# A change to a kernel

A Trainium2 kernel in raw Bass. Each change is traced through the code before it is run; then its result is given, and at the end why.

## The kernel

This version passes the check below. Parts that the changes do not touch are left out, as marked.

~~~python
from contextlib import ExitStack
import concourse.bass as bass
from concourse import mybir
F32 = mybir.dt.float32
I32 = mybir.dt.int32
U32 = mybir.dt.uint32
U8 = mybir.dt.uint8
ALU = mybir.AluOpType
ACT = mybir.ActivationFunctionType
AX_X = mybir.AxisListType.X
P = 128
BIG = 1e30
LN_EPS = 1e-5
SOFTMAX_EPS = 1e-16
NEG_SLOPE = 0.2
RSQRT_MAGIC = float(0x5F3759DF)
NEWTON_STEPS = 3
STAGE2_LINKS = 6
INV_SQRT_LINKS = 4 + 3 * NEWTON_STEPS
CHUNKS = 16
HOME = 32
UNIT = 4
SPREAD = 24
OVER = SPREAD - UNIT
SLOTS = HOME + OVER
HOMES = P // HOME
G_RING = 16
HALF = 8
A_RING = 8
GROUP = 4
ACC_RING = 4
UNROLL = 5
def gat_moe_kernel(nc, x, src, dst, W, att_src, att_dst, gnn_bias, router_w, w1, b1, w2, b2, out):
    N, D = x.shape
    E = src.shape[0]
    H, C = att_src.shape
    NX = router_w.shape[0]
    TILES = -(-N // P)
    FULL = N // P
    LAST = N - FULL * P
    EC = E // CHUNKS
    BLK = P - 3
    KB = EC // BLK
    NB = E // BLK
    NS = TILES * HOMES
# ... lines 46 to 48 left out
    BANK = 512 // (UNIT * H)
    MAX_PLACE = (ACC_RING - 1) * 2 * BANK + HOME // UNIT - 1
    assert MAX_PLACE < 128 and UNIT == 4 and BANK == 16
    ROW = D + H
    node_table = nc.dram_tensor("node_table", [TILES * P, ROW], F32).ap()
    edge_rows = nc.dram_tensor("edge_rows", [CHUNKS, KB, P, D], F32).ap()
    agg_table = nc.dram_tensor("agg_table", [TILES, P, 2 * H * P], F32).ap()
    with ExitStack() as ctx:
        def sb(name, shape, dt=F32):
            return ctx.enter_context(nc.sbuf_tensor(name, shape, dt))
        def sem(name):
            return ctx.enter_context(nc.semaphore(name))
        x_all = sb("x_all", [P, TILES, D])
        W_sb = sb("W_sb", [P, 2, H * C])
        expert_w = sb("expert_w", [P, 2, NX * 2 * D])
# ... lines 64 to 66 left out
        lo_hotT = [expert_w[:, 0, (1 + j) * HALF * P:(1 + j) * HALF * P + HALF * BLK] for j in range(2)]
        hi_picked = expert_w[0:BLK, 1, 0:HALF * TILES * H].rearrange("p (c n) -> p c n", c=HALF)
        hi_hot = expert_w[0:BLK, 1, 2048:2048 + HALF * TILES].rearrange("p (c n) -> p c n", c=HALF)
        reach_junk = expert_w[:, 1, 2560:2560 + NB]
        first_home_bc = expert_w[:, 1, 3072:3072 + NB]
        last_home_bc = expert_w[:, 1, 3584:3584 + NB]
        alpha = sb("alpha", [BLK, NB, H])
        dst_f = sb("dst_f", [BLK, NB])
        dst_rel = sb("dst_rel", [BLK, NB])
# ... lines 76 to 80 left out
        node_ids = sb("node_ids", [P, TILES * P])
        ident = sb("ident", [P, P])
        first_i = sb("first_i", [1, NB], I32)
        last_i = sb("last_i", [1, NB], I32)
# ... lines 85 to 87 left out
        home_f = sb("home_f", [1, NB])
# ... lines 89 to 95 left out
        ones_row = sb("ones_row", [1, P])
# ... lines 97 to 100 left out
        va = sb("va", [P, 2, 2 * H])
# ... lines 102 to 107 left out
        SC = EC + 2
        work = sb("work", [P, 5 * SC])
        edges_i = work[0:2 * CHUNKS, 0:EC].bitcast(I32)
        edges_f = work[0:2 * CHUNKS, SC:SC + EC]
        att_bc = work[:, 2 * SC:2 * SC + 2 * H * C].rearrange("p (a n) -> p a n", a=2)
        att_junk = work[:, 2 * SC + 2 * H * C:2 * SC + 2 * H * C + C]
        ids_i = work[:, 4 * SC:4 * SC + TILES * P // 2].bitcast(I32)
        o = 2 * SC + 2 * H * C + C
        row_tmp = work[0:1, o:o + NB].bitcast(I32)
        first_f = work[0:1, o + NB:o + 2 * NB]
        last_home_f = work[0:1, o + 2 * NB:o + 3 * NB]
        extra_sum = work[0:1, o + 3 * NB:o + 4 * NB + 1]
        assert o + 4 * NB + 1 <= 4 * SC
        extra_f = chain_rows[0:1, 0:NB]
        buf_E = work[:, 0:EC]
        buf_keep = work[:, SC:SC + EC + 1]
        buf_reset = work[:, 2 * SC:2 * SC + EC + 1]
        buf_F = work[:, 3 * SC:3 * SC + EC]
        buf_B = work[:, 4 * SC:4 * SC + EC]
        dst_scan_f = work[:, 3 * SC:3 * SC + EC + 2]
        dst_scan_i = work[:, 4 * SC:4 * SC + EC + 2].bitcast(I32)
        got_rows = [work[:, 3 * SC + j * HALF * ROW:3 * SC + (j + 1) * HALF * ROW].rearrange("p (s d) -> p s d", s=HALF)
                    for j in range(2)]
        o = 0
# ... lines 132 to 147 left out
        stats = sb("stats", [P, TILES, 6])
        mean = sb("mean", [P, TILES])
        rstd = sb("rstd", [P, TILES])
        half = sb("half", [P, TILES])
        inv_tmp = sb("inv_tmp", [P, TILES])
        ring1 = sb("ring1", [P, 2 * UNROLL * D])
        xn = [ring1[:, j * D:(j + 1) * D] for j in range(UNROLL)]
        xnT = [ring1[:, (UNROLL + j) * D:(UNROLL + j + 1) * D] for j in range(UNROLL)]
        carry = ring1[:, 0:4 * HOME * H].rearrange("p (s k d h) -> p s k d h", s=2, k=2, h=H)
        o1 = 4 * HOME * H
        hot = ring1[0:BLK, o1:o1 + A_RING * SPREAD].rearrange("p (s d) -> p s d", s=A_RING)
# ... lines 159 to 168 left out
        cols = sb("cols", [P, 8])
# ... lines 170 to 176 left out
        banks = ctx.enter_context(nc.psum_tensor("banks", [P, 8, 512], F32))
        bank = [banks[:, j, :] for j in range(8)]
# ... lines 179 to 182 left out
        in_x, in_edges, in_att, in_W, in_weights, in_small, in_scan = (
            sem("in_x"), sem("in_edges"), sem("in_att"), sem("in_W"), sem("in_weights"), sem("in_small"), sem("in_scan"))
        in_ends = sem("in_ends")
        dve_chain, pool_chain, act_chain = sem("dve_chain"), sem("pool_chain"), sem("act_chain")
        dve_mark, pool_mark = sem("dve_mark"), sem("pool_mark")
        consts_ready = sem("consts_ready")
        scan_read = sem("scan_read")
        x_pad = sem("x_pad")
        edges_ready = sem("edges_ready")
        edgesT_done, idx_ready = sem("edgesT_done"), sem("idx_ready")
        va_ready = sem("va_ready")
        xn_ready, xnT_done, xnT_ready, score_done, score_copied = (
            sem("xn_ready"), sem("xnT_done"), sem("xnT_ready"), sem("score_done"), sem("score_copied"))
        xn_stored = [sem(f"xn_stored{j}") for j in range(UNROLL)]
        tables_stored = sem("tables_stored")
        scan_pad = sem("scan_pad")
        idx_staged = sem("idx_staged")
# ... lines 200 to 202 left out
        lo_ready, loT_done, loT_ready = sem("lo_ready"), sem("loT_done"), sem("loT_ready")
# ... lines 204 to 208 left out
        home_row_ready, home_bc_done, step_cols_ready, step_row_done = (
            sem("home_row_ready"), sem("home_bc_done"), sem("step_cols_ready"), sem("step_row_done"))
# ... lines 211 to 226 left out
        scan_dst = dst.rearrange("(c j) -> c j", c=CHUNKS)
        block = ctx.enter_context(nc.Block())
        @block.sync
        def _(sp):
            sp.dma_start(edges_i[0:CHUNKS, :], src.rearrange("(c j) -> c j", c=CHUNKS)).then_inc(in_edges, 16)
            sp.dma_start(edges_i[CHUNKS:, :], scan_dst).then_inc(in_edges, 16)
            sp.wait_ge(x_pad, 1)
            sp.dma_start(x_all[:, 0:FULL, :], x[0:FULL * P, :].rearrange("(t p) d -> p t d", p=P)).then_inc(in_x, 16)
            sp.dma_start(x_all[0:LAST, FULL, :], x[FULL * P:N, :]).then_inc(in_x, 16)
            sp.dma_start(W_sb[:, :, :], W.rearrange("(k p) n -> p k n", p=P)).then_inc(in_W, 16)
            for a, att in enumerate((att_src, att_dst)):
                sp.dma_start(att_bc[:, a, :], att.rearrange("h c -> (h c)").partition_broadcast(P)).then_inc(in_att, 16)
            for row, at in ((first_i, 0), (last_i, BLK - 1)):
                sp.dma_start(row[:, :], dst.rearrange("(a b j) -> a b j", a=1, j=BLK)[:, :, at],
                             allow_slow_non_contiguous=True).then_inc(in_ends, 16)
            sp.dma_start(bias_bc[:, :], gnn_bias.partition_broadcast(P)).then_inc(in_small, 16)
            sp.dma_start(b2_sb[:, :], b2).then_inc(in_small, 16)
            for k in range(2):
                sp.dma_start(router_sb[:, k, :], router_w[:, k * P:(k + 1) * P].rearrange("e p -> p e"),
                             allow_slow_non_contiguous=True).then_inc(in_small, 16)
                sp.dma_start(b1_sb[:, :, k], b1[:, k * P:(k + 1) * P].rearrange("e p -> p e"),
                             allow_slow_non_contiguous=True).then_inc(in_small, 16)
            sp.wait_ge(scan_pad, 2)
            for h in range(H):
                r = h * CHUNKS
                sp.dma_start(dst_scan_i[r:r + CHUNKS, 1:EC + 1], scan_dst).then_inc(in_scan, 16)
                sp.dma_start(dst_scan_i[r + 1:r + CHUNKS, 0:1], scan_dst[0:CHUNKS - 1, EC - 1:EC],
                             allow_slow_non_contiguous=True).then_inc(in_scan, 16)
                sp.dma_start(dst_scan_i[r:r + CHUNKS - 1, EC + 1:EC + 2], scan_dst[1:CHUNKS, 0:1],
                             allow_slow_non_contiguous=True).then_inc(in_scan, 16)
            with sp.Fori(0, TILES // UNROLL) as i:
                for j in range(UNROLL):
                    sp.wait_ge(xn_ready, i * UNROLL + (j + 1))
                    sp.dma_start(node_table[:, 0:D].rearrange("(t p) d -> t p d", p=P)[bass.ds(i * UNROLL + j, 1), :, :]
                                 .rearrange("t p d -> (t p) d"), xn[j][:, :]).then_inc(xn_stored[j], 16)
            sp.wait_ge(score_copied, TILES)
            sp.dma_start(node_table[:, D:].rearrange("(t p) h -> p t h", p=P), score_all[:, :, 0:H]).then_inc(tables_stored, 16)
            with sp.Fori(0, KB) as k:
                for j in range(2):
# ... lines 266 to 283 left out
            def load_agg(j, n):
                sp.wait_ge(stage_out[j], (n + 1) * 16)
                sp.dma_start(aggt[j].rearrange("p m n -> p (m n)"),
                             agg_table[bass.ds(n * 2 + j, 1), :, :].rearrange("t p n -> (t p) n")).then_inc(agg_in[j], 16)
            def store_out(j, n):
                sp.wait_ge(y_free, (n * 2 + (j + 1)) * NX + 3)
                sp.dma_start(out[bass.ds((n * 2 + j) * P, P), :], res[j][:, :]).then_inc(out_stored[j], 16)
# ... lines 291 to 308 left out
        def _(pool):
            count = [0]
            def link(ins):
                count[0] += 1
                ins.then_inc(pool_chain, 1)
                pool.wait_ge(pool_chain, count[0])
            pool.memset(x_all[:, FULL, :], 0.0).then_inc(x_pad, 1)
            link(pool.memset(ident[:, :], 0.0))
            pool.affine_select(out=ident[:, :], in_=ident[:, :], compare_op=ALU.not_equal, fill=1.0, base=0,
                               pattern=[[-1, P]], channel_multiplier=1).then_inc(consts_ready, 1)
            link(pool.iota(expert_ids_i[:, :], pattern=[[1, NX]], base=0, channel_multiplier=0))
            pool.tensor_copy(expert_ids[:, :], expert_ids_i[:, :]).then_inc(consts_ready, 1)
            link(pool.iota(home_ids_i[:, :], pattern=[[0, 1]], base=0, channel_multiplier=1))
            pool.tensor_copy(home_ids[:, :], home_ids_i[:, :]).then_inc(consts_ready, 1)
            HALF_IDS = TILES * P // 2
            for n in range(2):
                link(pool.iota(ids_i[:, 0:HALF_IDS], pattern=[[1, HALF_IDS]], base=n * HALF_IDS, channel_multiplier=0))
                link(pool.tensor_copy(node_ids[:, n * HALF_IDS:(n + 1) * HALF_IDS], ids_i[:, 0:HALF_IDS]))
            pool.memset(dst_scan_i[:, 0:1], -1).then_inc(scan_pad, 1)
            pool.memset(dst_scan_i[:, EC + 1:EC + 2], -1).then_inc(scan_pad, 1)
            pool.wait_ge(idx_ready, 1)
            pool.wait_ge(tables_stored, 16)
            for j in range(UNROLL):
                pool.wait_ge(xn_stored[j], 16 * (TILES // UNROLL))
            pool.wait_ge(scan_read, 1)
            with pool.Fori(0, KB) as k:
                for j in range(2):
                    pool.wait_ge(rows_stored[j], k * 16)
# ... lines 337 to 350 left out
            def alphas(b, blocks, width):
                return alpha[:, bass.ds(b, blocks), :].unsqueeze(2).to_broadcast([BLK, blocks, width, H])
# ... lines 353 to 372 left out
            with pool.Fori(0, NB // G_RING) as i:
# ... lines 374 to 378 left out
                with pool.Else():
                    for slot in range(G_RING):
# ... lines 381 to 384 left out
                        with pool.If(more > 0):
                            with pool.Fori(0, more) as d:
# ... lines 387 to 398 left out
                                pool.wait_ge(extra_hot_ready, n + 1)
                                pool.wait_ge(acc_free, at + d + 1)
                                pool.wait_ge(acc_free2, at + d + 1)
                                pool.tensor_tensor(
                                    extra[:, bass.ds(n % 2, 1), :].rearrange("p o (d h) -> p o d h", h=H),
# ... lines 404 to 406 left out
        def _(pe):
            pe.wait_ge(consts_ready, 2)
            pe.wait_ge(edges_ready, 1)
            for k in range(KB):
                m = pe.transpose(bank[k // 16][0:BLK, (k % 16) * 32:(k % 16) * 32 + 32],
                                 edges_f[:, k * BLK:(k + 1) * BLK], ident[0:32, 0:32])
            m.then_inc(edgesT_done, 1)
            pe.wait_ge(va_ready, 1)
            with pe.Fori(0, TILES // UNROLL) as i:
                for j in range(UNROLL):
                    pe.wait_ge(xn_ready, i * UNROLL + (j + 1))
                    pe.wait_ge(score_copied, i * UNROLL)
                    pe.transpose(bank[2 + j][:, 0:P], xn[j][:, 0:P], ident[:, :])
                    pe.transpose(bank[2 + j][:, P:D], xn[j][:, P:D], ident[:, :]).then_inc(xnT_done, 1)
                for j in range(UNROLL):
                    pe.wait_ge(xnT_ready, i * UNROLL + (j + 1))
                    for k in range(2):
                        m = pe.matmul(bank[2 + j][:, D:D + 2 * H], xnT[j][:, k * P:(k + 1) * P], va[:, k, :],
                                      start=(k == 0), stop=(k == 1))
                    m.then_inc(score_done, 1)
            pe.wait_ge(home_row_ready, 1)
            for to, row in ((0, first_f), (1, home_f), (7, last_home_f)):
                m = pe.matmul(bank[to][:, 0:NB], ones_row[0:1, :], row[0:1, :], start=True, stop=True)
            m.then_inc(home_bc_done, 1)
            pe.wait_ge(step_cols_ready, 1)
            pe.transpose(bank[1][0:1, 0:P], step_cols[:, 0:1], ident[:, :]).then_inc(step_row_done, 1)
            pe.wait_ge(steps_ready, 1)
            pe.wait_ge(score_copied, TILES)
            def turn_lo(j, n):
                pe.wait_ge(lo_ready, n + 1)
                pe.wait_ge(loT_ready, n)
                for c in range(HALF):
                    m = pe.transpose(bank[c // 4][:, (c % 4) * P:(c % 4) * P + BLK], lo_hot[:, c, :], ident[0:BLK, 0:BLK])
                m.then_inc(loT_done, 1)
            def pick_lo(j, n):
                pe.wait_ge(loT_ready, n + 1)
                pe.wait_ge(hi_read, n)
                for c in range(HALF):
                    m = pe.matmul(bank[2 + c // 2][0:BLK, (c % 2) * TILES * H:(c % 2 + 1) * TILES * H],
                                  lo_hotT[j][:, c * BLK:(c + 1) * BLK], score_all[:, :, H:2 * H], start=True, stop=True)
                m.then_inc(hi_done, 1)
# ... lines 448 to 474 left out
            def add_block(at, slot):
                for k in range(2):
                    m = pe.matmul(units[:, bass.ds(at + k * BANK, SPREAD // UNIT), :],
                                  rows[0:BLK, slot, k * P:(k + 1) * P],
                                  spread[:, slot % A_RING, :].rearrange("p (q n) -> p q n", n=UNIT * H),
                                  start=False, stop=True, skip_group_check=True)
                    m.then_inc(progress if k else block_done, 1)
# ... lines 482 to 517 left out
            def project(j, n):
                pe.wait_ge(agg_in[j], (n + 1) * 16)
                for k in range(2):
                    for h in range(H):
                        m = pe.matmul(bank[0][:, 0:C], aggt[j][:, k * H + h, :], W_sb[:, k, h * C:(h + 1) * C],
                                      start=(k == 0 and h == 0), stop=(k == 1 and h == H - 1))
                m.then_inc(proj_done, 1)
            def turn_tn(j, t):
                pe.wait_ge(tn_ready, t + 1)
                for k in range(2):
                    m = pe.transpose(bank[1][:, k * P:(k + 1) * P], tn[j][:, k * P:(k + 1) * P], ident[:, :])
                m.then_inc(tr_done, 1)
            def router(j, t):
                pe.wait_ge(tT_ready, t + 1)
                for k in range(2):
                    m = pe.matmul(bank[1][:, D:D + NX], tT[j][:, k, :], router_sb[:, k, :], start=(k == 0), stop=(k == 1))
                m.then_inc(logit_done, 1)
            def turn_comb(j, t):
                pe.wait_ge(comb_ready, t + 1)
                pe.transpose(bank[1][0:NX, 384:384 + P], comb[j][:, :], ident[:, :]).then_inc(combT_done, 1)
            def bias_mix(t):
                pe.wait_ge(combT_ready, t + 1)
                pe.matmul(bank[1][:, 0:D], combT[:, :], b2_sb[:, :], start=True, stop=True).then_inc(b2_done, 1)
            def up(j, e):
                for f in range(2):
                    for k in range(2):
                        m = pe.matmul(h_bank[e % 3][:, f * P:(f + 1) * P], w1_sb[:, e, k, f * P:(f + 1) * P],
                                      tT[j][:, k, :], start=(k == 0), stop=(k == 1))
                m.then_inc(hT_done, 1)
            def down(j, e, t):
                pe.wait_ge(h_ready, t * NX + (e + 1))
                pe.wait_ge(y_free, t * NX + ((2, 3, 1)[e] if e < 3 else e + 1))
                for f in range(2):
                    m = pe.matmul(y_bank[e % 3][:, 0:D], h_sb[e % 3][:, f, :], w2_sb[:, e, f, :],
                                  start=(f == 0), stop=(f == 1))
                m.then_inc(y_done, 1)
# ... lines 554 to 595 left out
            def copy_lo(j, n):
                act.wait_ge(loT_done, n + 1)
                for q in range(2):
                    c = act.copy(lo_hotT[j][:, q * 4 * BLK:(q + 1) * 4 * BLK].rearrange("p (c n) -> p c n", c=4),
                                 bank[q].rearrange("p (c n) -> p c n", c=4)[:, :, 0:BLK])
                c.then_inc(loT_ready, 1)
# ... lines 602 to 617 left out
            def tile_out(j, n):
                for v in range(HOMES):
                    at = (n * 2 + j) * HOMES + v
                    last = act.value_load(steps_to[0:1, bass.ds(at, 1)], min_val=0, max_val=2 * NB + NS)
                    act.wait_ge(progress, last)
                    act.copy(carry[:, v % 2, :, 0:OVER, :], sums[:, v, :, HOME:SLOTS, :]).then_inc(carried, 1)
                    act.wait_ge(summed, at + 1)
                    act.copy(bank[2 * v][:, 0:SLOTS * H], zeros[:, 0:1].to_broadcast([P, SLOTS * H])).then_inc(acc_free, 1)
                act.dma_start(agg_table[bass.ds(n * 2 + j, 1), :, :].rearrange("t p n -> (t p) n"),
                              stage[j].rearrange("p m n -> p (m n)")).then_inc(stage_out[j], 16)
# ... lines 628 to 632 left out
            def turn(j, t):
                act.wait_ge(tr_done, t + 1)
                act.copy(tT[j][:, :, :], bank[1][:, 0:D].rearrange("p (k n) -> p k n", k=2)).then_inc(tT_ready, 1)
            def route(j, t):
                act.wait_ge(shift_ready, t + 1)
                act.activation(small[j][:, 8:8 + NX], bank[1][:, D:D + NX], ACT.Exp, bias=small[j][:, 0:1],
                               accum_out=small[j][:, 1:2]).then_inc(exp_ready, 1)
            def mix(t):
                act.wait_ge(combT_done, t + 1)
                act.copy(combT[:, :], bank[1][0:NX, 384:384 + P]).then_inc(combT_ready, 1)
            def gelus(e, t):
                act.wait_ge(hT_done, t * NX + (e + 1))
                for f in range(2):
                    g = act.activation(h_sb[e % 3][:, f, :], h_bank[e % 3][:, f * P:(f + 1) * P], ACT.Gelu,
                                       bias=b1_sb[:, e, f:f + 1])
                g.then_inc(h_ready, 1)
            def tile(j, n, ahead):
                t = n * 2 + j
                for e in range(NX):
                    gelus(e, t)
                    if ahead and e == 3:
                        turn(1 - j, t + 1)
                    if ahead and e == 4:
                        route(1 - j, t + 1)
                if ahead:
                    mix(t + 1)
# ... lines 659 to 666 left out
        def _(dve):
            count = [0]
            def link(ins):
                count[0] += 1
                ins.then_inc(dve_chain, 1)
                dve.wait_ge(dve_chain, count[0])
            link(dve.memset(zeros[:, :], 0.0))
            def inv_sqrt(chained, y, var, t, half_v):
                chained(dve.tensor_scalar(half_v, var, LN_EPS, None, ALU.add))
                chained(dve.tensor_single_scalar(t.bitcast(I32), half_v.bitcast(I32), 1, op=ALU.arith_shift_right))
                chained(dve.tensor_scalar(y.bitcast(I32), t.bitcast(I32), -1.0, RSQRT_MAGIC, ALU.mult, ALU.add))
                chained(dve.tensor_scalar(half_v, half_v, -0.5, None, ALU.mult))
                for _ in range(NEWTON_STEPS):
                    chained(dve.tensor_tensor(t, y, y, ALU.mult))
                    chained(dve.tensor_tensor(t, t, half_v, ALU.mult))
                    chained(dve.scalar_tensor_tensor(y, t, 1.5, y, ALU.add, ALU.mult))
            link(dve.memset(ones_row[:, :], 1.0))
            link(dve.memset(src_k[:, :, :], 0))
            link(dve.memset(dst_k[:, :, :], 0))
            dve.wait_ge(in_edges, 32)
            dve.tensor_copy(edges_f, edges_i).then_inc(edges_ready, 1)
            dve.wait_ge(in_x, 32)
            with dve.Fori(0, TILES) as t:
                dve.bn_stats(stats[:, bass.ds(t, 1), :].rearrange("p t s -> p (t s)"),
                             x_all[:, bass.ds(t, 1), :].rearrange("p t d -> p (t d)")).then_inc(dve_chain, 1)
            count[0] += TILES
            dve.wait_ge(dve_chain, count[0])
            link(dve.tensor_tensor(mean[:, :], stats[:, :, 1], stats[:, :, 4], ALU.add))
            link(dve.tensor_scalar(mean[:, :], mean[:, :], 0.5, None, ALU.mult))
            link(dve.tensor_tensor(half[:, :], stats[:, :, 1], stats[:, :, 4], ALU.subtract))
            link(dve.tensor_scalar(half[:, :], half[:, :], 0.5, None, ALU.mult))
            link(dve.tensor_tensor(half[:, :], half[:, :], half[:, :], ALU.mult))
            link(dve.tensor_tensor(rstd[:, :], stats[:, :, 2], stats[:, :, 5], ALU.add))
            link(dve.scalar_tensor_tensor(rstd[:, :], rstd[:, :], 1.0 / D, half[:, :], ALU.mult, ALU.add))
            inv_sqrt(link, rstd[:, :], rstd[:, :], half[:, :], inv_tmp[:, :])
            dve.wait_ge(in_att, 32)
            dve.wait_ge(in_W, 16)
            for a in range(2):
                for k in range(2):
                    for h in range(H):
                        link(dve.tensor_tensor_reduce(out=att_junk, in0=W_sb[:, k, h * C:(h + 1) * C],
                                                      in1=att_bc[:, a, h * C:(h + 1) * C], scale=1.0, scalar=0.0,
                                                      op0=ALU.mult, op1=ALU.add,
                                                      accum_out=va[:, k, a * H + h:a * H + h + 1]))
            dve.sem_inc(va_ready, 1)
            with dve.Fori(0, TILES // UNROLL) as i:
                for j in range(UNROLL):
                    dve.wait_ge(xn_stored[j], i * 16)
                    dve.wait_ge(xnT_done, i * UNROLL)
                    dve.tensor_scalar(xn[j][:, :].unsqueeze(1), x_all[:, bass.ds(i * UNROLL + j, 1), :],
                                      mean[:, bass.ds(i * UNROLL + j, 1)], rstd[:, bass.ds(i * UNROLL + j, 1)],
                                      ALU.subtract, ALU.mult).then_inc(xn_ready, 1)
            dve.wait_ge(edgesT_done, 1)
            for n, (k0, k1) in enumerate(((0, 16), (16, KB))):
                v = bank[n][0:BLK, 0:(k1 - k0) * 32].rearrange("p (k c) -> p k c", c=32)
# ... lines 722 to 729 left out
            link(dve.tensor_copy(dst_hi[:, :, :], dst_k[:, :, :]))
            dve.wait_ge(in_ends, 32)
            link(dve.tensor_single_scalar(row_tmp[:, :], first_i[:, :], ACC_RING * HOME - 1, op=ALU.bitwise_and))
            link(dve.tensor_single_scalar(row_tmp[:, :], row_tmp[:, :], 2, op=ALU.arith_shift_right))
# ... lines 734 to 758 left out
            link(dve.tensor_reduce(far_f[:, 1, :], extra_f[:, :].rearrange("p (i b) -> p i b", b=G_RING), AX_X, ALU.max))
            link(dve.tensor_tensor(far_f[:, 0, :], far_f[:, 0, :], far_f[:, 1, :], ALU.add))
            link(dve.tensor_copy(far[:, :], far_f[:, 0, :]))
            dve.wait_ge(consts_ready, 3)
            dve.wait_ge(home_bc_done, 1)
            link(dve.scalar_tensor_tensor(dst_rel[:, :], bank[0][0:BLK, 0:NB], -1.0, dst_f[:, :], ALU.mult, ALU.add))
            link(dve.tensor_scalar(reach_junk[0:BLK, :], dst_rel[:, :], float(SPREAD), None, ALU.is_ge))
# ... lines 766 to 776 left out
            dve.wait_ge(step_row_done, 1)
            dve.tensor_copy(steps_to[:, :], bank[1][0:1, 0:P]).then_inc(steps_ready, 1)
            dve.wait_ge(in_scan, 16 * 3 * H)
            link(dve.tensor_copy(dst_scan_f, dst_scan_i))
            link(dve.tensor_tensor(buf_keep, dst_scan_f[:, 0:EC + 1], dst_scan_f[:, 1:EC + 2], ALU.is_equal))
            dve.sem_inc(scan_read, 1)
            link(dve.tensor_scalar(buf_reset, buf_keep, 1.0, BIG, ALU.subtract, ALU.mult))
            link(dve.tensor_reduce(cols[:, 2:3], buf_keep[:, 0:EC], AX_X, ALU.min))
            link(dve.tensor_reduce(cols[:, 3:4], buf_keep[:, 1:EC + 1], AX_X, ALU.min))
            link(dve.tensor_scalar(cols[:, 4:6], cols[:, 2:4], 1.0, BIG, ALU.subtract, ALU.mult))
            def one_hot_lo(k, j, n):
                dve.wait_ge(loT_done, n)
                dve.tensor_tensor(lo_hot[:, :, :], node_ids[0:BLK, 0:P].unsqueeze(1).to_broadcast([BLK, HALF, P]),
                                  dst_lo[:, bass.ds(k, 1), j * HALF:(j + 1) * HALF].rearrange("p o c -> p (o c)")
                                  .unsqueeze(2).to_broadcast([BLK, HALF, P]), ALU.is_equal).then_inc(lo_ready, 1)
            def pick_hi(k, j, l):
                l(dve.tensor_tensor(hi_hot[:, :, :], node_ids[0:BLK, 0:TILES].unsqueeze(1).to_broadcast([BLK, HALF, TILES]),
                                    dst_hi[:, bass.ds(k, 1), j * HALF:(j + 1) * HALF].rearrange("p o c -> p (o c)")
                                    .unsqueeze(2).to_broadcast([BLK, HALF, TILES]), ALU.is_equal))
                dve.wait_ge(hi_done, k * 2 + (j + 1))
                for q in range(HALF // 2):
                    m = dve.tensor_tensor(
                        hi_picked[:, 2 * q:2 * q + 2, :].rearrange("p c (t h) -> p c t h", h=H),
                        bank[2 + q][0:BLK, 0:2 * TILES * H].rearrange("p (c t h) -> p c t h", c=2, h=H),
                        hi_hot[:, 2 * q:2 * q + 2, :].unsqueeze(3).to_broadcast([BLK, 2, TILES, H]), ALU.mult)
                m.then_inc(hi_read, 1)
                dve.wait_ge(hi_read, k * 2 + (j + 1))
                l(dve.tensor_reduce(score_d[j][:, :, :], hi_picked[:, :, :].rearrange("p c (t h) -> p c h t", h=H),
                                    AX_X, ALU.add))
            def edge_score(k, j, l):
                dve.wait_ge(got[j], k * (16 * HALF) + 16 * HALF)
                dve.tensor_tensor(edge_z[:, :, :], got_rows[j][0:BLK, :, D:ROW], score_d[j][:, :, :], ALU.add)\
                    .then_inc(got_used[j], 1)
                dve.wait_ge(got_used[j], k + 1)
                if j == 0:
                    dve.wait_ge(edgeT_done, k)
                l(dve.scalar_tensor_tensor(
                    edge_e[:, :].rearrange("p (h c) -> p c h", h=H)[:, j * HALF:(j + 1) * HALF, :], edge_z[:, :, :],
                    NEG_SLOPE, edge_z[:, :, :], ALU.mult, ALU.max))
# ... lines 816 to 819 left out
            with dve.Fori(0, KB) as k:
                at = [0]
                def link_k(ins):
                    at[0] += 1
                    ins.then_inc(dve_chain, 1)
                    dve.wait_ge(dve_chain, k * STAGE2_LINKS + (base + at[0]))
                one_hot_lo(k + 1, 0, k * 2 + 2)
                pick_hi(k, 1, link_k)
                edge_score(k, 0, link_k)
                one_hot_lo(k + 1, 1, k * 2 + 3)
                pick_hi(k + 1, 0, link_k)
                edge_score(k, 1, link_k)
                dve.sem_inc(edge_ready, 1)
                assert at[0] == STAGE2_LINKS
            count[0] += KB * STAGE2_LINKS
            dve.wait_ge(edge_copied, KB)
            for j in range(2):
                dve.wait_ge(rows_stored[j], 16 * KB)
            turn = [0]
            def chained_scan(res_v, data0, data1, all_keep, op0, op1, init, back):
# ... lines 840 to 844 left out
                link(dve.tensor_copy(cols[:, 1:2], all_keep))
                dve.tensor_copy(cols[:, 0:1], end).then_inc(col_ready, 1)
                dve.wait_ge(row_done, n + 1)
                link(dve.tensor_copy(chain_rows[0:1, 0:2 * P], bank[0][0:1, 0:2 * P]))
# ... lines 849 to 880 left out
            def tile_sums(j, n):
                dve.wait_ge(stage_out[j], n * 16)
                for v in range(HOMES):
                    dve.wait_ge(carried, (n * 2 + j) * HOMES + (v + 1))
                    dve.tensor_tensor(stage[j].rearrange("p (k h) n -> p k n h", k=2)[:, :, v * HOME:(v + 1) * HOME, :],
                                      sums[:, v, :, 0:HOME, :], carry[:, (v + 1) % 2, :, :, :], ALU.add).then_inc(summed, 1)
                    dve.wait_ge(summed, (n * 2 + j) * HOMES + (v + 1))
                    dve.memset(bank[2 * v + 1][:, 0:SLOTS * H], 0.0).then_inc(acc_free2, 1)
# ... lines 889 to 898 left out
            def linker(t, at):
                k = [at]
                def link_t(ins, nop_after=False):
                    k[0] += 1
                    ins.then_inc(dve_chain, 1)
                    dve.wait_ge(dve_chain, t * per_tile + (start + k[0]))
                    if nop_after:
                        dve.sem_inc(dve_mark, 1)
                link_t.count = k
                return link_t
            def normalise(j, t):
                l = linker(t, 0)
                s = small[j]
                dve.wait_ge(proj_done, t + 1)
                l(dve.scalar_tensor_tensor(y1[j][:, :].unsqueeze(1), bank[0][:, 0:D].unsqueeze(1), 1.0 / H,
                                           x_all[:, bass.ds(t, 1), :], ALU.mult, ALU.add))
                l(dve.bn_stats(s[:, 40:46], y1[j][:, :]), True)
                l(dve.bn_aggr(s[:, 46:48], s[:, 40:46]))
                inv_sqrt(l, s[:, 48:49], s[:, 47:48], s[:, 66:67], s[:, 67:68])
                dve.tensor_scalar(tn[j][:, :], y1[j][:, :], s[:, 46:47], s[:, 48:49], ALU.subtract, ALU.mult)\
                    .then_inc(tn_ready, 1)
                assert l.count[0] == head_links
# ... lines 921 to 940 left out
            def begin(j, t, n):
                l = linker(t, head_links + route_links)
                dve.wait_ge(out_stored[j], n * 16)
                l(dve.tensor_tensor(res[j][:, :], y1[j][:, :], tn[j][:, :], ALU.add))
                dve.wait_ge(b2_done, t + 1)
                l(dve.tensor_tensor(res[j][:, :], res[j][:, :], bank[1][:, 0:D], ALU.add))
            def mix(j, t, e):
                dve.wait_ge(y_done, t * NX + (e + 1))
                dve.scalar_tensor_tensor(res[j][:, :], y_bank[e % 3][:, 0:D], comb[j][:, e:e + 1], res[j][:, :],
                                         ALU.mult, ALU.add).then_inc(y_free, 1)
                if e < NX - 1:
                    dve.wait_ge(y_free, t * NX + (e + 4))
            def tile(j, n, ahead):
                t = n * 2 + j
                if ahead:
                    normalise(1 - j, t + 1)
                for e in range(NX):
                    mix(j, t, e)
                    if ahead and e == 2:
                        route(1 - j, t + 1)
                if ahead:
                    begin(1 - j, t + 1, n + j)
# ... lines 963 to 969 left out
_INS = ['x', 'src', 'dst', 'L0_gnn_W', 'L0_gnn_att_src', 'L0_gnn_att_dst', 'L0_gnn_bias', 'L0_ffn_router_w',
        'L0_ffn_w1', 'L0_ffn_b1', 'L0_ffn_w2', 'L0_ffn_b2']
def kernel(**inputs):
# ... lines 973 to 978 left out
    for name in _INS:
        a = _np.ascontiguousarray(inputs[name])
        arrays[f"in_{name}"] = a
        args.append(nc.dram_tensor(f"in_{name}", a.shape, _mybir.dt.from_np(a.dtype), kind="ExternalInput").ap())
    args.append(nc.dram_tensor("out_0", inputs['x'].shape, _mybir.dt.float32, kind="ExternalOutput").ap())
# ... lines 984 to 987 left out
~~~

## The check

Each version is built for the chip and then run in the instruction-level simulator with its race detector on. The run must end, and the outputs must be finite and agree with the reference within bounds. A version can fail by a data race, a semaphore race, a deadlock, NaN or inf, wrong values, a read of memory that it has not written, or a refusal by the build. The simulator fills memory that was never written with NaN and refuses most reads of bytes that still belong to an earlier tile.

## Change 1, to the kernel above

~~~diff
--- before.py
+++ after.py
@@ -15,7 +15,7 @@
 NEG_SLOPE = 0.2
 RSQRT_MAGIC = float(0x5F3759DF)
 NEWTON_STEPS = 3
-STAGE2_LINKS = 6
+STAGE2_LINKS = 8
 INV_SQRT_LINKS = 4 + 3 * NEWTON_STEPS
 CHUNKS = 16
 HOME = 32
@@ -67,9 +67,9 @@
         lo_hotT = [expert_w[:, 0, (1 + j) * HALF * P:(1 + j) * HALF * P + HALF * BLK] for j in range(2)]
         hi_picked = expert_w[0:BLK, 1, 0:HALF * TILES * H].rearrange("p (c n) -> p c n", c=HALF)
         hi_hot = expert_w[0:BLK, 1, 2048:2048 + HALF * TILES].rearrange("p (c n) -> p c n", c=HALF)
-        reach_junk = expert_w[:, 1, 2560:2560 + NB]
-        first_home_bc = expert_w[:, 1, 3072:3072 + NB]
-        last_home_bc = expert_w[:, 1, 3584:3584 + NB]
+        stage1 = expert_w[:, :, :].rearrange("p a n -> p (a n)")
+        xn = stage1[:, 0:TILES * D].rearrange("p (t d) -> p t d", d=D)
+        reach_junk, first_home_bc, last_home_bc = (stage1[:, TILES * D + n * NB:TILES * D + (n + 1) * NB] for n in range(3))
         alpha = sb("alpha", [BLK, NB, H])
         dst_f = sb("dst_f", [BLK, NB])
         dst_rel = sb("dst_rel", [BLK, NB])
@@ -109,23 +109,25 @@
         work = sb("work", [P, 5 * SC])
         edges_i = work[0:2 * CHUNKS, 0:EC].bitcast(I32)
         edges_f = work[0:2 * CHUNKS, SC:SC + EC]
-        att_bc = work[:, 2 * SC:2 * SC + 2 * H * C].rearrange("p (a n) -> p a n", a=2)
-        att_junk = work[:, 2 * SC + 2 * H * C:2 * SC + 2 * H * C + C]
-        ids_i = work[:, 4 * SC:4 * SC + TILES * P // 2].bitcast(I32)
-        o = 2 * SC + 2 * H * C + C
-        row_tmp = work[0:1, o:o + NB].bitcast(I32)
-        first_f = work[0:1, o + NB:o + 2 * NB]
-        last_home_f = work[0:1, o + 2 * NB:o + 3 * NB]
-        extra_sum = work[0:1, o + 3 * NB:o + 4 * NB + 1]
-        assert o + 4 * NB + 1 <= 4 * SC
+        o = 3 * SC
+        att_bc = work[:, o:o + 2 * H * C].rearrange("p (a n) -> p a n", a=2)
+        o += 2 * H * C
+        att_junk = work[:, o:o + C]
+        o += C
+        ids_i = work[:, o:o + TILES * P // 2].bitcast(I32)
+        assert o + TILES * P // 2 <= 5 * SC
+        o = TILES * D
+        row_tmp = stage1[0:1, o:o + NB].bitcast(I32)
+        first_f = stage1[0:1, o + NB:o + 2 * NB]
+        last_home_f = stage1[0:1, o + 2 * NB:o + 3 * NB]
+        extra_sum = stage1[0:1, o + 3 * NB:o + 4 * NB + 1]
         extra_f = chain_rows[0:1, 0:NB]
         buf_E = work[:, 0:EC]
         buf_keep = work[:, SC:SC + EC + 1]
         buf_reset = work[:, 2 * SC:2 * SC + EC + 1]
         buf_F = work[:, 3 * SC:3 * SC + EC]
         buf_B = work[:, 4 * SC:4 * SC + EC]
-        dst_scan_f = work[:, 3 * SC:3 * SC + EC + 2]
-        dst_scan_i = work[:, 4 * SC:4 * SC + EC + 2].bitcast(I32)
+        dst_scan = work[:, 2 * SC:2 * SC + EC + 2].bitcast(I32)
         got_rows = [work[:, 3 * SC + j * HALF * ROW:3 * SC + (j + 1) * HALF * ROW].rearrange("p (s d) -> p s d", s=HALF)
                     for j in range(2)]
         o = 0
@@ -151,8 +153,7 @@
         half = sb("half", [P, TILES])
         inv_tmp = sb("inv_tmp", [P, TILES])
         ring1 = sb("ring1", [P, 2 * UNROLL * D])
-        xn = [ring1[:, j * D:(j + 1) * D] for j in range(UNROLL)]
-        xnT = [ring1[:, (UNROLL + j) * D:(UNROLL + j + 1) * D] for j in range(UNROLL)]
+        xnT = [ring1[:, j * D:(j + 1) * D] for j in range(UNROLL)]
         carry = ring1[:, 0:4 * HOME * H].rearrange("p (s k d h) -> p s k d h", s=2, k=2, h=H)
         o1 = 4 * HOME * H
         hot = ring1[0:BLK, o1:o1 + A_RING * SPREAD].rearrange("p (s d) -> p s d", s=A_RING)
@@ -186,14 +187,13 @@
         dve_chain, pool_chain, act_chain = sem("dve_chain"), sem("pool_chain"), sem("act_chain")
         dve_mark, pool_mark = sem("dve_mark"), sem("pool_mark")
         consts_ready = sem("consts_ready")
-        scan_read = sem("scan_read")
         x_pad = sem("x_pad")
         edges_ready = sem("edges_ready")
         edgesT_done, idx_ready = sem("edgesT_done"), sem("idx_ready")
         va_ready = sem("va_ready")
         xn_ready, xnT_done, xnT_ready, score_done, score_copied = (
             sem("xn_ready"), sem("xnT_done"), sem("xnT_ready"), sem("score_done"), sem("score_copied"))
-        xn_stored = [sem(f"xn_stored{j}") for j in range(UNROLL)]
+        xn_stored = sem("xn_stored")
         tables_stored = sem("tables_stored")
         scan_pad = sem("scan_pad")
         idx_staged = sem("idx_staged")
@@ -230,15 +230,15 @@
         def _(sp):
             sp.dma_start(edges_i[0:CHUNKS, :], src.rearrange("(c j) -> c j", c=CHUNKS)).then_inc(in_edges, 16)
             sp.dma_start(edges_i[CHUNKS:, :], scan_dst).then_inc(in_edges, 16)
+            for row, at in ((first_i, 0), (last_i, BLK - 1)):
+                sp.dma_start(row[:, :], dst.rearrange("(a b j) -> a b j", a=1, j=BLK)[:, :, at],
+                             allow_slow_non_contiguous=True).then_inc(in_ends, 16)
             sp.wait_ge(x_pad, 1)
             sp.dma_start(x_all[:, 0:FULL, :], x[0:FULL * P, :].rearrange("(t p) d -> p t d", p=P)).then_inc(in_x, 16)
             sp.dma_start(x_all[0:LAST, FULL, :], x[FULL * P:N, :]).then_inc(in_x, 16)
             sp.dma_start(W_sb[:, :, :], W.rearrange("(k p) n -> p k n", p=P)).then_inc(in_W, 16)
             for a, att in enumerate((att_src, att_dst)):
                 sp.dma_start(att_bc[:, a, :], att.rearrange("h c -> (h c)").partition_broadcast(P)).then_inc(in_att, 16)
-            for row, at in ((first_i, 0), (last_i, BLK - 1)):
-                sp.dma_start(row[:, :], dst.rearrange("(a b j) -> a b j", a=1, j=BLK)[:, :, at],
-                             allow_slow_non_contiguous=True).then_inc(in_ends, 16)
             sp.dma_start(bias_bc[:, :], gnn_bias.partition_broadcast(P)).then_inc(in_small, 16)
             sp.dma_start(b2_sb[:, :], b2).then_inc(in_small, 16)
             for k in range(2):
@@ -249,16 +249,15 @@
             sp.wait_ge(scan_pad, 2)
             for h in range(H):
                 r = h * CHUNKS
-                sp.dma_start(dst_scan_i[r:r + CHUNKS, 1:EC + 1], scan_dst).then_inc(in_scan, 16)
-                sp.dma_start(dst_scan_i[r + 1:r + CHUNKS, 0:1], scan_dst[0:CHUNKS - 1, EC - 1:EC],
+                sp.dma_start(dst_scan[r:r + CHUNKS, 1:EC + 1], scan_dst).then_inc(in_scan, 16)
+                sp.dma_start(dst_scan[r + 1:r + CHUNKS, 0:1], scan_dst[0:CHUNKS - 1, EC - 1:EC],
                              allow_slow_non_contiguous=True).then_inc(in_scan, 16)
-                sp.dma_start(dst_scan_i[r:r + CHUNKS - 1, EC + 1:EC + 2], scan_dst[1:CHUNKS, 0:1],
+                sp.dma_start(dst_scan[r:r + CHUNKS - 1, EC + 1:EC + 2], scan_dst[1:CHUNKS, 0:1],
                              allow_slow_non_contiguous=True).then_inc(in_scan, 16)
             with sp.Fori(0, TILES // UNROLL) as i:
-                for j in range(UNROLL):
-                    sp.wait_ge(xn_ready, i * UNROLL + (j + 1))
-                    sp.dma_start(node_table[:, 0:D].rearrange("(t p) d -> t p d", p=P)[bass.ds(i * UNROLL + j, 1), :, :]
-                                 .rearrange("t p d -> (t p) d"), xn[j][:, :]).then_inc(xn_stored[j], 16)
+                sp.wait_ge(xn_ready, i * UNROLL + UNROLL)
+                sp.dma_start(node_table[:, 0:D].rearrange("(t p) d -> p t d", p=P)[:, bass.ds(i * UNROLL, UNROLL), :],
+                             xn[:, bass.ds(i * UNROLL, UNROLL), :]).then_inc(xn_stored, 16)
             sp.wait_ge(score_copied, TILES)
             sp.dma_start(node_table[:, D:].rearrange("(t p) h -> p t h", p=P), score_all[:, :, 0:H]).then_inc(tables_stored, 16)
             with sp.Fori(0, KB) as k:
@@ -313,6 +312,8 @@
                 ins.then_inc(pool_chain, 1)
                 pool.wait_ge(pool_chain, count[0])
             pool.memset(x_all[:, FULL, :], 0.0).then_inc(x_pad, 1)
+            pool.memset(dst_scan[:, 0:1], -1).then_inc(scan_pad, 1)
+            pool.memset(dst_scan[:, EC + 1:EC + 2], -1).then_inc(scan_pad, 1)
             link(pool.memset(ident[:, :], 0.0))
             pool.affine_select(out=ident[:, :], in_=ident[:, :], compare_op=ALU.not_equal, fill=1.0, base=0,
                                pattern=[[-1, P]], channel_multiplier=1).then_inc(consts_ready, 1)
@@ -324,13 +325,10 @@
             for n in range(2):
                 link(pool.iota(ids_i[:, 0:HALF_IDS], pattern=[[1, HALF_IDS]], base=n * HALF_IDS, channel_multiplier=0))
                 link(pool.tensor_copy(node_ids[:, n * HALF_IDS:(n + 1) * HALF_IDS], ids_i[:, 0:HALF_IDS]))
-            pool.memset(dst_scan_i[:, 0:1], -1).then_inc(scan_pad, 1)
-            pool.memset(dst_scan_i[:, EC + 1:EC + 2], -1).then_inc(scan_pad, 1)
             pool.wait_ge(idx_ready, 1)
             pool.wait_ge(tables_stored, 16)
-            for j in range(UNROLL):
-                pool.wait_ge(xn_stored[j], 16 * (TILES // UNROLL))
-            pool.wait_ge(scan_read, 1)
+            pool.wait_ge(xn_stored, 16 * (TILES // UNROLL))
+            pool.wait_ge(va_ready, 1)
             with pool.Fori(0, KB) as k:
                 for j in range(2):
                     pool.wait_ge(rows_stored[j], k * 16)
@@ -411,23 +409,26 @@
                 m = pe.transpose(bank[k // 16][0:BLK, (k % 16) * 32:(k % 16) * 32 + 32],
                                  edges_f[:, k * BLK:(k + 1) * BLK], ident[0:32, 0:32])
             m.then_inc(edgesT_done, 1)
-            pe.wait_ge(va_ready, 1)
-            with pe.Fori(0, TILES // UNROLL) as i:
+            pe.wait_ge(home_row_ready, 1)
+            for to, row in ((0, first_f), (1, home_f), (7, last_home_f)):
+                m = pe.matmul(bank[to][:, 0:NB], ones_row[0:1, :], row[0:1, :], start=True, stop=True)
+            m.then_inc(home_bc_done, 1)
+            for i in range(TILES // UNROLL):
                 for j in range(UNROLL):
-                    pe.wait_ge(xn_ready, i * UNROLL + (j + 1))
-                    pe.wait_ge(score_copied, i * UNROLL)
-                    pe.transpose(bank[2 + j][:, 0:P], xn[j][:, 0:P], ident[:, :])
-                    pe.transpose(bank[2 + j][:, P:D], xn[j][:, P:D], ident[:, :]).then_inc(xnT_done, 1)
+                    n = i * UNROLL + j
+                    pe.wait_ge(xn_ready, n + 1)
+                    if i:
+                        pe.wait_ge(score_copied, n + 1 - UNROLL)
+                    pe.transpose(bank[2 + j][:, 0:P], xn[:, n, 0:P], ident[:, :])
+                    pe.transpose(bank[2 + j][:, P:D], xn[:, n, P:D], ident[:, :]).then_inc(xnT_done, 1)
+                if i == 0:
+                    pe.wait_ge(va_ready, 1)
                 for j in range(UNROLL):
                     pe.wait_ge(xnT_ready, i * UNROLL + (j + 1))
                     for k in range(2):
                         m = pe.matmul(bank[2 + j][:, D:D + 2 * H], xnT[j][:, k * P:(k + 1) * P], va[:, k, :],
                                       start=(k == 0), stop=(k == 1))
                     m.then_inc(score_done, 1)
-            pe.wait_ge(home_row_ready, 1)
-            for to, row in ((0, first_f), (1, home_f), (7, last_home_f)):
-                m = pe.matmul(bank[to][:, 0:NB], ones_row[0:1, :], row[0:1, :], start=True, stop=True)
-            m.then_inc(home_bc_done, 1)
             pe.wait_ge(step_cols_ready, 1)
             pe.transpose(bank[1][0:1, 0:P], step_cols[:, 0:1], ident[:, :]).then_inc(step_row_done, 1)
             pe.wait_ge(steps_ready, 1)
@@ -685,37 +686,6 @@
             link(dve.memset(dst_k[:, :, :], 0))
             dve.wait_ge(in_edges, 32)
             dve.tensor_copy(edges_f, edges_i).then_inc(edges_ready, 1)
-            dve.wait_ge(in_x, 32)
-            with dve.Fori(0, TILES) as t:
-                dve.bn_stats(stats[:, bass.ds(t, 1), :].rearrange("p t s -> p (t s)"),
-                             x_all[:, bass.ds(t, 1), :].rearrange("p t d -> p (t d)")).then_inc(dve_chain, 1)
-            count[0] += TILES
-            dve.wait_ge(dve_chain, count[0])
-            link(dve.tensor_tensor(mean[:, :], stats[:, :, 1], stats[:, :, 4], ALU.add))
-            link(dve.tensor_scalar(mean[:, :], mean[:, :], 0.5, None, ALU.mult))
-            link(dve.tensor_tensor(half[:, :], stats[:, :, 1], stats[:, :, 4], ALU.subtract))
-            link(dve.tensor_scalar(half[:, :], half[:, :], 0.5, None, ALU.mult))
-            link(dve.tensor_tensor(half[:, :], half[:, :], half[:, :], ALU.mult))
-            link(dve.tensor_tensor(rstd[:, :], stats[:, :, 2], stats[:, :, 5], ALU.add))
-            link(dve.scalar_tensor_tensor(rstd[:, :], rstd[:, :], 1.0 / D, half[:, :], ALU.mult, ALU.add))
-            inv_sqrt(link, rstd[:, :], rstd[:, :], half[:, :], inv_tmp[:, :])
-            dve.wait_ge(in_att, 32)
-            dve.wait_ge(in_W, 16)
-            for a in range(2):
-                for k in range(2):
-                    for h in range(H):
-                        link(dve.tensor_tensor_reduce(out=att_junk, in0=W_sb[:, k, h * C:(h + 1) * C],
-                                                      in1=att_bc[:, a, h * C:(h + 1) * C], scale=1.0, scalar=0.0,
-                                                      op0=ALU.mult, op1=ALU.add,
-                                                      accum_out=va[:, k, a * H + h:a * H + h + 1]))
-            dve.sem_inc(va_ready, 1)
-            with dve.Fori(0, TILES // UNROLL) as i:
-                for j in range(UNROLL):
-                    dve.wait_ge(xn_stored[j], i * 16)
-                    dve.wait_ge(xnT_done, i * UNROLL)
-                    dve.tensor_scalar(xn[j][:, :].unsqueeze(1), x_all[:, bass.ds(i * UNROLL + j, 1), :],
-                                      mean[:, bass.ds(i * UNROLL + j, 1)], rstd[:, bass.ds(i * UNROLL + j, 1)],
-                                      ALU.subtract, ALU.mult).then_inc(xn_ready, 1)
             dve.wait_ge(edgesT_done, 1)
             for n, (k0, k1) in enumerate(((0, 16), (16, KB))):
                 v = bank[n][0:BLK, 0:(k1 - k0) * 32].rearrange("p (k c) -> p k c", c=32)
@@ -759,6 +729,36 @@
             link(dve.tensor_reduce(far_f[:, 1, :], extra_f[:, :].rearrange("p (i b) -> p i b", b=G_RING), AX_X, ALU.max))
             link(dve.tensor_tensor(far_f[:, 0, :], far_f[:, 0, :], far_f[:, 1, :], ALU.add))
             link(dve.tensor_copy(far[:, :], far_f[:, 0, :]))
+            dve.wait_ge(in_x, 32)
+            with dve.Fori(0, TILES // UNROLL) as i:
+                for j in range(UNROLL):
+                    dve.bn_stats(stats[:, bass.ds(i * UNROLL + j, 1), :].rearrange("p t s -> p (t s)"),
+                                 x_all[:, bass.ds(i * UNROLL + j, 1), :].rearrange("p t d -> p (t d)")).then_inc(dve_chain, 1)
+            count[0] += TILES
+            dve.wait_ge(dve_chain, count[0])
+            link(dve.tensor_tensor(mean[:, :], stats[:, :, 1], stats[:, :, 4], ALU.add))
+            link(dve.tensor_scalar(mean[:, :], mean[:, :], 0.5, None, ALU.mult))
+            link(dve.tensor_tensor(half[:, :], stats[:, :, 1], stats[:, :, 4], ALU.subtract))
+            link(dve.tensor_scalar(half[:, :], half[:, :], 0.5, None, ALU.mult))
+            link(dve.tensor_tensor(half[:, :], half[:, :], half[:, :], ALU.mult))
+            link(dve.tensor_tensor(rstd[:, :], stats[:, :, 2], stats[:, :, 5], ALU.add))
+            link(dve.scalar_tensor_tensor(rstd[:, :], rstd[:, :], 1.0 / D, half[:, :], ALU.mult, ALU.add))
+            inv_sqrt(link, rstd[:, :], rstd[:, :], half[:, :], inv_tmp[:, :])
+            dve.wait_ge(in_att, 32)
+            dve.wait_ge(in_W, 16)
+            for a in range(2):
+                for k in range(2):
+                    for h in range(H):
+                        link(dve.tensor_tensor_reduce(out=att_junk, in0=W_sb[:, k, h * C:(h + 1) * C],
+                                                      in1=att_bc[:, a, h * C:(h + 1) * C], scale=1.0, scalar=0.0,
+                                                      op0=ALU.mult, op1=ALU.add,
+                                                      accum_out=va[:, k, a * H + h:a * H + h + 1]))
+            dve.sem_inc(va_ready, 1)
+            with dve.Fori(0, TILES // UNROLL) as i:
+                for j in range(UNROLL):
+                    t = i * UNROLL + j
+                    dve.tensor_scalar(xn[:, bass.ds(t, 1), :], x_all[:, bass.ds(t, 1), :], mean[:, bass.ds(t, 1)],
+                                      rstd[:, bass.ds(t, 1)], ALU.subtract, ALU.mult).then_inc(xn_ready, 1)
             dve.wait_ge(consts_ready, 3)
             dve.wait_ge(home_bc_done, 1)
             link(dve.scalar_tensor_tensor(dst_rel[:, :], bank[0][0:BLK, 0:NB], -1.0, dst_f[:, :], ALU.mult, ALU.add))
@@ -777,13 +777,10 @@
             dve.wait_ge(step_row_done, 1)
             dve.tensor_copy(steps_to[:, :], bank[1][0:1, 0:P]).then_inc(steps_ready, 1)
             dve.wait_ge(in_scan, 16 * 3 * H)
-            link(dve.tensor_copy(dst_scan_f, dst_scan_i))
-            link(dve.tensor_tensor(buf_keep, dst_scan_f[:, 0:EC + 1], dst_scan_f[:, 1:EC + 2], ALU.is_equal))
-            dve.sem_inc(scan_read, 1)
-            link(dve.tensor_scalar(buf_reset, buf_keep, 1.0, BIG, ALU.subtract, ALU.mult))
-            link(dve.tensor_reduce(cols[:, 2:3], buf_keep[:, 0:EC], AX_X, ALU.min))
-            link(dve.tensor_reduce(cols[:, 3:4], buf_keep[:, 1:EC + 1], AX_X, ALU.min))
+            link(dve.tensor_tensor(cols[:, 2:4], dst_scan[:, 0:2], dst_scan[:, EC:EC + 2], ALU.is_equal))
             link(dve.tensor_scalar(cols[:, 4:6], cols[:, 2:4], 1.0, BIG, ALU.subtract, ALU.mult))
+            dve.wait_ge(xn_stored, 16 * (TILES // UNROLL))
+            dve.wait_ge(xnT_done, TILES)
             def one_hot_lo(k, j, n):
                 dve.wait_ge(loT_done, n)
                 dve.tensor_tensor(lo_hot[:, :, :], node_ids[0:BLK, 0:P].unsqueeze(1).to_broadcast([BLK, HALF, P]),
@@ -829,9 +826,15 @@
                 one_hot_lo(k + 1, 1, k * 2 + 3)
                 pick_hi(k + 1, 0, link_k)
                 edge_score(k, 1, link_k)
+                at_k = bass.ds(k * BLK, BLK)
+                link_k(dve.tensor_tensor(buf_keep[:, at_k], dst_scan[:, at_k], dst_scan[:, bass.ds(k * BLK + 1, BLK)],
+                                         ALU.is_equal))
+                link_k(dve.tensor_scalar(buf_reset[:, at_k], buf_keep[:, at_k], 1.0, BIG, ALU.subtract, ALU.mult))
                 dve.sem_inc(edge_ready, 1)
                 assert at[0] == STAGE2_LINKS
             count[0] += KB * STAGE2_LINKS
+            link(dve.tensor_tensor(buf_keep[:, EC:EC + 1], dst_scan[:, EC:EC + 1], dst_scan[:, EC + 1:EC + 2], ALU.is_equal))
+            link(dve.tensor_scalar(buf_reset[:, EC:EC + 1], buf_keep[:, EC:EC + 1], 1.0, BIG, ALU.subtract, ALU.mult))
             dve.wait_ge(edge_copied, KB)
             for j in range(2):
                 dve.wait_ge(rows_stored[j], 16 * KB)
~~~

### Trace

1. The diff in order, without judgement.
 - `STAGE2_LINKS` goes 6 to 8.
 - `stage1` is a flat view of `expert_w`. It holds `xn` for all tiles, then three NB-wide regions.
 - `work`: `att_bc`, `att_junk`, `ids_i` go to 3*SC onward. `row_tmp`, `first_f`, `last_home_f`, `extra_sum` go to `stage1`. `dst_scan` sits at 2*SC, on `buf_reset`.
 - `xnT` takes the front of `ring1`.
 - `scan_read` goes; `xn_stored` becomes one semaphore.
 - SP: `in_ends` loads move earlier, scans load `dst_scan`, and each store carries five tiles.
 - Pool: pads move first; `va_ready` replaces `scan_read`.
 - PE: home broadcasts (banks 0, 1, 7) precede the now static score loop (banks 2 to 6), with a finer `score_copied` wait.
 - DVE: layer norm moves after edge work, `cols` is a two-column compare, and keep/reset are built inside the stage-2 loop.

2. Sizes. `assert ... BANK == 16` gives 512//(4H) = 16, so H = 8, and H*CHUNKS = 128 scan rows fill all partitions. N and E are not printed. `bank[0][:, 0:C]` is scaled and added to D-wide rows, so C = D = 256, as the two 128-wide halves require. The old assert needed 4352 + 4NB + 1 <= 2SC; with NB = 16KB and SC = 125KB + 2 this means KB >= 24. `bank[0][:, 0:NB]` needs NB <= 512. TILES is a multiple of 5 and at most 32.

3. Does `stage1` fit? The old `3584 + NB` slice inside NX*512 columns implies NX >= 8, so at least 8192 floats. With TILES = 20 and KB = 25 as a plausible case, 5120 + 4*400 + 1 = 6721. For `ids_i`, 4352 + 1280 = 5632 against 2SC = 6254. Both fit. Thirty tiles would overrun, 7680 + 4*384 + 1 = 9217; the exact shapes are unseen, which leaves a small remainder of doubt.

4. Do the new row views collide with the broadcasts? `row_tmp` shares columns with `reach_junk`, `first_f` with `first_home_bc`, and `last_home_f` with `last_home_bc`. PE reads `first_f` and `last_home_f` in the three matmuls. DVE reaches the broadcast part only after `dve.wait_ge(home_bc_done, 1)`, raised by the last of them. The Trainium skill's TensorE page states that matmuls complete in program order, so one increment covers all three. The row helpers themselves are used by the linked DVE chain. `xn` ends at TILES*D, just below.

5. Home broadcasts earlier: banks 0 and 1 first hold edge transposes. DVE unpacks them after `edgesT_done`, and `home_row_ready` depends on rows computed later in that stream. The increment line itself is left out, but its order relative to the unpacking is not changed by the diff. Afterwards PE works on banks 2 to 6 while DVE reads 0, 1 and 7, so there is no shared bank.

6. Is there a cycle? DVE needs `in_edges`, `edgesT_done`, `in_ends`, then `in_x`, `in_att`, `in_W`. SP issues `in_ends` before `x_pad`, and Pool raises `x_pad` first without waiting. PE waits `home_row_ready`, which comes before DVE's `in_x` part. DVE then computes `va` and all `xn` with no wait on PE, and next waits `home_bc_done`, already reachable. PE finishes scores before `step_cols_ready`; ACT serves those. SP waits `scan_pad` 2, which Pool now raises without any dependence. No cycle appears.

7. PE score loop, i = 0: n = 0..4 wait `xn_ready` 1..5, transpose, then `va_ready`, then matmuls. At i = 1, j = 0, n = 5 waits `score_copied` >= 1; j = 4 waits 5. At i = 3, n = 19 waits 15. Bank 2+j is overwritten once the copy of tile n-5 is counted, provided ACT copies in tile order. ACT's loop is left out, but one count per tile (`TILES` total) fits that. Could ACT overwrite `xnT[j]` early? Its copy follows a new `xnT_done`, which PE issues after all earlier matmuls in order, and transposes complete after them. This closes.

8. `xn` lifetime. SP at i = 0 waits `xn_ready` 5 and stores tiles 0..4; at i = 3 it waits 20. Shapes on both sides are [128, 5, 256]. Several stores share `xn_stored`, where the skill's DMA page warns that intermediate counts can be filled by another transfer. The waits ask for the complete 16*(TILES//UNROLL), so the warning does not bite. `lo_hot`, `lo_hotT` and `hi_picked` reuse these bytes. DVE waits that total and `xnT_done` TILES before its first `one_hot_lo`. ACT's `copy_lo` follows `loT_done`, hence follows `lo_ready`.

9. `got_rows` spans 3*SC plus 2*8*264 = 4224 floats, over `att_bc` and `att_junk`. Pool now waits `va_ready`, raised after the linked reduces that read `att_bc`, which themselves followed `in_att` 32. `ids_i` is Pool's own, linked, and begins at offset 4352, beyond both. The removed `scan_read` guarded scan buffers that no longer lie there. `dst_scan` at 2*SC ends at 2*SC + EC + 2 = 3*SC, touching neither.

10. `dst_scan` against `buf_reset`, the riskiest overlay. At k = 0 keep reads columns 0..124 and 1..125, then reset writes 0..124. At k = 1 the reads are 125..249 and 126..250; column 125 is still intact. At k = 24 (EC = 3125) the reads are 3000..3125 and reset stops at 3124. The tail reads 3125 and 3126, still destinations, then writes 3125. Every producer and reader pair is separated by `link_k` or `link`. `dve.wait_ge(in_scan, 16 * 3 * H)` requires the complete 384 beforehand.

11. `buf_keep` at SC overlaps `edges_f`, on partitions 0..31. PE's last read of it is covered by the earlier `edgesT_done` wait. Int32 inputs are converted to fp32, exact below 2^24, and node ids are below 4096. SBUF operands at matching start partitions are legal for VectorE.

12. Is the two-column compare equal to the former min? Column 2 is dst[0] == dst[EC] and column 3 is dst[1] == dst[EC+1]. The former took the min of keep 0..EC-1 and of 1..EC, so they agree if dst is sorted. The block ends `first_i` and `last_i` as home ranges, and the segment scan, rest on sorted edges. The pads of -1 at chunk 0 and at the last chunk give 0 either way. `cols` is computed before the reset writes begin.

13. Link counts per trip: `pick_hi` gives 2 twice, `edge_score` 1 twice, and two new ones make 8, so the assert holds. At k = 0 the last wait is base + 8; at k = 24 it is 192 + base + 8, matching `count[0] += KB * 8`. Layer norm's bn_stats adds 5 per trip over 4 trips = TILES, then one total wait. Moving it leaves the Python count consistent with issue order.

14. Partly unseen are ACT's stage 1, `chained_scan`, and the views at lines 132 to 147; no verdict rests on them. The riskiest access is the in-place `buf_reset` write over `dst_scan`, closed by the k*BLK+1 read staying ahead of the write and by `link_k`. The second is `got_rows` over `att_bc`, closed by `pool.wait_ge(va_ready, 1)`. No fault was found, so a pass is the forecast, with residual risk in the unprinted shapes and ACT's copy order.

Verdict before the run: it passes the check (chance of passing: 85 in 100).

### Result

The version failed with a data race.

~~~text
RaceCondition: Single-core race (core 0)
READ(node_ids) without proper synchronization with prior op WRITE(node_ids) which is Pool instruction #16, but this READ is only synchronized with Pool instructions through #14.
Prior Instruction I-301 :  PL TensorCopy wait:S[pool_chain]>=4 out=[dt.float32@node_ids_set:[[3200, 128], [1, 1600]]] in=[dt.int32@work_set+13733:[[15635, 128], [1, 1600]]]  update:S[pool_chain]++1
Current Instruction I-6224 : DVE TensorTensor wait:S[loT_done]>=0 out=[dt.float32@expert_w_set:[[8192, 125], [1, 1024]]] in=[dt.float32@node_ids_set:[[3200, 125], [0, 8], [1, 128]], dt.float32@dst_lo_set:[[416, 125], [1, 8], [0, 128]]] op=AluOpType.is_equal  update:S[lo_ready]++1
~~~

## Trying a fix

DVE I-6224, the first `one_hot_lo`, reads `node_ids` while known to be behind Pool only through #14; Pool #16, I-301, is the copy of ids 0 to 1599. Formerly both `scan_pad` memsets followed both `node_ids` copies on Pool, so `scan_pad`, the scan DMAs and `dve.wait_ge(in_scan, 16 * 3 * H)` ordered those copies before DVE. The change moved the memsets ahead of them, and `consts_ready` 3 stops at `home_ids`. `pick_hi` depends on the same copies. A repair must supply an edge from them to DVE. The links count ident 1, `expert_ids_i` 2, `home_ids_i` 3, then 4 to 7 for two iota and copy pairs, matching I-301's wait for 4. Waiting for `pool_chain` 7 beside `consts_ready` covers every later reader and keeps the pads early.

~~~diff
--- before.py
+++ after.py
@@ -761,4 +761,5 @@
                                       rstd[:, bass.ds(t, 1)], ALU.subtract, ALU.mult).then_inc(xn_ready, 1)
             dve.wait_ge(consts_ready, 3)
+            dve.wait_ge(pool_chain, 7)
             dve.wait_ge(home_bc_done, 1)
             link(dve.scalar_tensor_tensor(dst_rel[:, :], bank[0][0:BLK, 0:NB], -1.0, dst_f[:, :], ALU.mult, ALU.add))
~~~

Count 7 includes the increments of both copies, so each `node_ids` read follows them. Pool reaches it before its first wait on another engine, so no cycle arises. Any later `pool_chain` increments would come after Pool's own wait for 7, so they should not race with this wait. The remaining risk is another ordering that `scan_read` or the late pads once supplied, or a fault in left-out lines that this early message hid. Chance of passing: 83 in 100.

The patched version passed the check.

The run confirms that the missing order was the fault and that no other fault shows in the check; the patched version was not run on a chip. The wait cures the fault and keeps the early pads. Both printed one-hots read only columns from the first-half copy, which count 5 covers, so 7 is a margin for left-out readers. A wait just before `one_hot_lo` would also do for the printed reads.

## Why change 1 failed

The deciding rule is in the Trainium skill's architecture overview: the engines run in parallel and synchronise only through semaphores, and unsynchronised access to the same memory is a real hazard. Before the change, the two pad memsets protected these reads, because they were issued after Pool had waited for its `node_ids` copies. A chip is exposed, although Pool's copies start early and a given run would likely be right (not run).

The trace in hindsight. No step visited `node_ids`. Step 6 noted that SP waits `scan_pad` 2, "which Pool now raises without any dependence", and used this only to rule out a cycle. Step 9 dismissed the area with "`ids_i` is Pool's own, linked", which covers the staging buffer but not its output, read by DVE. Listing Pool's printed increments that DVE waits on would have shown that none after the loop came before DVE's first `one_hot_lo`. Step 14 said that no verdict rests on the left-out lines, yet step 7 had assumed the order of ACT's copies, which are among them.

One trip count was also off. The message gives 3200 `node_ids` columns, so TILES = 25, and step 13's "4 trips" is five. `stage1` then ends at 6400 + 1601 = 8001, under the 8192 row, so step 3's conclusion holds.

To carry over. When a change moves an instruction that raises a semaphore ahead of other work on its engine, list the reads and writes it used to follow, and find, for each conflicting access by another engine or a DMA that relied on that order, another wait that still covers it.
